# A change to a kernel

A Trainium2 kernel in raw Bass. Each change is traced through the code before it is run; then its result is given, and at the end why.

## The inputs

From the reference program:

~~~python
kernel_name = 'mk_early_fusion_embed_d1_tok_img256_r4_73974f'
~~~

The reference program's inputs, by name, type and shape:

~~~text
x: float32 [64, 64, 64, 3]
x_txt: int32 [64, 77]
L0_tok_fc0_w: float32 [3, 32]
L0_tok_fc0_b: float32 [32]
L0_tok_ln0_g: float32 [32]
L0_tok_ln0_b: float32 [32]
L0_tok_w1r: float32 [4, 32, 32, 12, 12]
L0_tok_w1i: float32 [4, 32, 32, 12, 12]
L0_tok_w2r: float32 [4, 32, 32, 12, 12]
L0_tok_w2i: float32 [4, 32, 32, 12, 12]
L0_tok_conv_w: float32 [4, 32, 32]
L0_tok_conv_b: float32 [4, 32]
L0_tok_ln_g: float32 [4, 32]
L0_tok_ln_b: float32 [4, 32]
L0_tok_fc1_w: float32 [32, 128]
L0_tok_fc1_b: float32 [128]
L0_tok_fc2_w: float32 [128, 64]
L0_tok_fc2_b: float32 [64]
L0_tok_fc3_w: float32 [64, 1]
L0_tok_fc3_b: float32 [1]
L0_txt_token_emb: float32 [8000, 64]
L0_txt_instr_emb: float32 [1024, 64]
L0_txt_arg_emb: float32 [1024, 64]
L0_txt_gamma: float32 [64]
L0_txt_beta: float32 [64]
L0_attn_W_qkv: float32 [192, 64]
L0_attn_W_proj: float32 [64, 64]
L0_attn_b_proj: float32 [64]
L0_attn_temperature: float32 [1]
L0_ffn_route_id: int32 [64]
L0_ffn_Wi: float32 [128, 64]
L0_ffn_bi: float32 [128]
L0_ffn_Wr: float32 [2, 16, 128, 128]
L0_ffn_br: float32 [2, 16, 128]
L0_ffn_Ws: float32 [2, 1, 128, 128]
L0_ffn_bs: float32 [2, 1, 128]
L0_ffn_Wo: float32 [64, 128]
L0_ffn_bo: float32 [64]
~~~

## The kernel

This version passes the check below. Parts that the changes do not touch are left out, as marked.

~~~python
import numpy as np
import concourse.bass as bass
from concourse import mybir
from contextlib import ExitStack, nullcontext
F32 = mybir.dt.float32
I32 = mybir.dt.int32
ALU = mybir.AluOpType
ACT = mybir.ActivationFunctionType
AX = mybir.AxisListType
IMGS, Y, X, C = 64, 64, 64, 32
PAIRS = IMGS // 2
KX, KYH = 12, 12
KY = 2 * KYH
MODES = KYH * KX
LAYERS = 4
CH = C // 2
STEM = 0
COUPLES = PAIRS // 2
TRIG = 2 * KX
EPS = 1e-5
TXT = 77
TOK = Y + TXT
TH = (TXT + 1) // 2
GATHERS = 8
XCH = 4
WCH = MODES // COUPLES
ROWBUFS = 6
def at_least(eng, sem, value):
    if isinstance(value, int) and value <= 0:
        return
    eng.wait_ge(sem, value)
def waits_apart(eng, passed):
    eng.sem_inc(passed, 1)
# ... lines 34 to 44 left out
def behind(i, p, j, lag, per):
    n, j = divmod(per * p + j - lag, per)
    i, p = i + n // 2, n % 2
    if isinstance(i, int) and not 0 <= i < COUPLES:
        return None
    return i, p, j
def token_network(nc, t, tokens):
    with ExitStack() as ctx:
        def sb(name, shape, dt=F32):
            return ctx.enter_context(nc.sbuf_tensor(name, shape, dt))
        def sem(name):
            return ctx.enter_context(nc.semaphore(name))
        h_dram = nc.dram_tensor("h_scratch", [PAIRS, 128, 16 * 128], F32).ap()
        g_dram = nc.dram_tensor("g_scratch", [KY, 2, IMGS, 2, 6 * CH * 2], F32).ap()
# ... lines 59 to 67 left out
        sq = [sb(f"sq{u}", [128, C + 1, 16]) for u in range(2)]
# ... lines 69 to 73 left out
        sums, root, inv, step = ([sb(f"{n}{h}", [128, 2, 16]) for h in range(2)] for n in ("sums", "root", "inv", "step"))
# ... lines 75 to 78 left out
        xin = [sb(f"xin{p}", [128, 2, 128]) for p in range(2)]
        spare = [tile[:].rearrange("p u c v r -> p (u c v r)") for tile in hp]
        by_pixel = lambda n: spare[1][:, 256 * n:256 * n + 256].rearrange("p (u k v r) -> p u k v r", u=2, k=XCH, v=2)
        xp, hx = [by_pixel(p) for p in range(2)], [by_pixel(2 + p) for p in range(2)]
        hxT = [spare[1][0:48, 1024 + 512 * h:1536 + 512 * h] for h in range(2)]
        asx = spare[0][:, 0:2 * KX * XCH * 2].rearrange("p (x k s) -> p x k s", k=XCH, s=2)
# ... lines 85 to 92 left out
        gbx = sb("gbx", [128, LAYERS, 2, C])
        dyi = sb("dyi", [128, 2, 32])
        ex = sb("ex", [128, 128])
        sgn = sb("sgn", [128, 1])
        side = sb("side", [128, 1])
        cw = sb("cw", [128, LAYERS, 2 * C])
        cwm = sb("cwm", [128, LAYERS, 2])
# ... lines 100 to 107 stand in the diff
        stem_gb = sb("stem_gb", [128, 4])
        fc1 = sb("fc1", [128, 128])
        fc1b = sb("fc1b", [128, 1])
        fc2 = sb("fc2", [128, 64])
        fc2b = sb("fc2b", [128, 1])
# ... lines 113 to 120 left out
        PAD = 64
        add = [a1[:, b, 0:PAD + TXT] for b in range(2)]
# ... lines 123 to 125 left out
        by_row = lambda flat: flat.rearrange("p (a n) -> p a n", n=64)
        a2_rows = [by_row(tile[:].rearrange("p u n -> p (u n)")) for tile in a2]
        rows1 = [(slice(0, C), by_row(a1[:].rearrange("p y n -> p (y n)"))), (slice(C, TH), a2_rows[0][:, 0:TH - C])]
        rows2 = [(slice(0, 9), a2_rows[0][:, 7:16]), (slice(9, 25), a2_rows[1]), (slice(25, TH), more)]
        ps = ctx.enter_context(nc.psum_tensor("ps", [128, 8, 512], F32))
# ... lines 131 to 137 stand in the diff
        a_ps = ps[:, 7, 0:8 * TRIG * 2]
        hx_ps, ax_ps, xk_ps = ps[0:48, 4, :], ps[:, 7, 0:XCH * TRIG * 2], ps[:, 7, 256:256 + MODES]
        xs_ps = ps[:, 5:7, 0:MODES]
        f1_ps, f2_ps, f3_ps = ps[:, 4:8, :], ps[:, 4:6, :], ps[:, 3, :]
        const_in = sem("const_in")
        late_in = sem("late_in")
        xin_ones = sem("xin_ones")
        small_step = sem("small_step")
        passed = sem("passed")
        zeroed = sem("zeroed")
        consts_ready = sem("consts_ready")
        xin_in = [sem(f"xin_in{p}") for p in range(2)]
        w_in = sem("w_in")
        w_mean = sem("w_mean")
        w_sub = sem("w_sub")
# ... lines 153 to 158 stand in the diff
        newton = sem("newton")
        dc_ready = sem("dc_ready")
        rstd_ready = sem("rstd_ready")
        norm_ready = sem("norm_ready")
        gain_ready = sem("gain_ready")
# ... lines 164 to 167 left out
        xp_in = [sem(f"xp_in{p}") for p in range(2)]
        hx_psr = sem("hx_psr")
# ... lines 170 to 172 left out
        a_psr = sem("a_psr")
# ... lines 174 to 195 left out
        txt_in = sem("txt_in")
        scan = sem("scan")
        idx_ready = sem("idx_ready")
        gathered = sem("gathered")
        tnorm = sem("tnorm")
# ... lines 201 to 211 stand in the diff
        def rank(s, g):
            return s * PAIRS + g
        def where(i, p, h, lag):
            c = behind(i, p, h, lag, 2)
            return c and (2 * c[0] + c[1], c[2])
# ... lines 217 to 220 left out
        def load_rows(eng, b, g, c):
            src = g_dram[:, c, bass.ds(2 * g, 2)].rearrange("k m b n -> k (m b n)")
            eng.dma_start(gin[64 * c:64 * c + KY].rearrange("k m s a c -> k (m s a c)"), src).then_inc(gt_in[b], 16)
            for n in range(2):
                eng.dma_start(gin[64 * c + 32:64 * c + 32 + KY, :, n].rearrange("k m a c -> k m (a c)"),
                              src.rearrange("k (m s n) -> k m s n", m=4, s=2)[:, :, 1 - n]).then_inc(gt_in[b], 16)
# ... lines 227 to 244 left out
        def _(sp):
            for dst, src in loads:
                sp.dma_start(dst[:], src[:]).then_inc(const_in, 16)
# ... lines 248 to 252 left out
            def load_xp(i, p):
                sp.dma_start(xp[p][:, :, 0:XCH - 1].rearrange("p u k v r -> p u (k v r)"), t["xp"][bass.ds(2 * i + p, 1)]
                             .rearrange("a p u n -> (a p) u n")).then_inc(xp_in[p], 16)
# ... lines 256 to 259 left out
            for dst, src in late_loads:
                sp.dma_start(dst[:], src[:]).then_inc(late_in, 16)
            for dst, name in ((state[:], "state"), (pos, "pos"), (txt_gb[:], "txt_gb")):
                sp.dma_start(dst, t[name]).then_inc(txt_in, 16)
            sp.wait_ge(zeroed, 1)
            def load_w(s, i):
                if not (isinstance(i, int) and i == 0 and isinstance(s, int) and s == 0):
# ... lines 267 to 279 left out
            def stem_step(i, p, h):
                g = 2 * i + p
                if behind(i, p, h, 0, 2):
                    if p == 0 and h == 0:
                        load_w(0, i)
                    if h == 1 and (nxt := behind(i, p, 0, -4, 2)):
                        sp.wait_ge(main_ready, 2 * rank(0, g) + 2)
                        waits_apart(sp, passed)
                        load_x(nxt[0], nxt[1])
                if h == 0 and not (isinstance(i, int) and g == 0) and behind(i, p, h, 0, 2) and (nxt := behind(i, p, h, -2, 2)):
                    sp.wait_ge(norm_ready, 4 * g)
                    waits_apart(sp, passed)
                    load_xp(nxt[0], nxt[1])
                if c := where(i, p, h, 3):
                    store_h(0, *c)
            each_step(sp, stem_step, 2, 2)
            def load_both(b, g):
                for c in range(2):
# ... lines 298 to 312 left out
            def layer_pass(s):
                between(s, False)
                def step(i, p, h):
# ... lines 316 to 318 left out
                    if nxt := where(i, p, h, -2):
                        sp.wait_ge(main_ready, 2 * rank(s, g) + h + 1)
# ... lines 321 to 331 left out
            def last_pass(s):
                between(s, True)
                def step(i, p, h):
                    g = 2 * i + p
                    if behind(i, p, h, 0, 2) and (nxt := where(i, p, h, -4)):
# ... lines 337 to 340 left out
                        sp.wait_ge(main_ready, 2 * rank(s, g) + h + 1)
# ... lines 342 to 356 left out
                    if isinstance(i, int) and i == COUPLES - 1 and p == 0 and h == 0:
# ... lines 358 to 361 left out
            with sp.Fori(1, LAYERS) as s:
                layer_pass(s)
            last_pass(LAYERS)
# ... lines 365 to 368 left out
        def _(pe):
            pe.wait_ge(const_in, NCONST)
            pe.wait_ge(consts_ready, CONSTS)
            def keep_awake(bank, columns, count):
                for _ in range(count):
                    if columns > 128:
                        moving = ident[:].unsqueeze(1).to_broadcast([128, columns // 128, 128])
                    else:
                        moving = ident[:, 0:columns]
# ... lines 378 to 391 stand in the diff
                if h == 0:
                    if is_last(s):
                        pe.wait_ge(zl_ready, 8 * g + 8)
                    else:
                        for c in range(2):
                            pe.wait_ge(zb_ready[c], rank(s, g) - PAIRS + 1)
                for u in range(2):
                    k = slice(64 * u, 64 * u + 2 * TRIG)
                    nc.tensor.matmul(main_ps(s, h, u), ex[k], zb[b][k, h, :],
                                     start=True, stop=False, skip_group_check=True, tile_position=(64 * u, 0))
            def conv(s, b, g, h):
                if is_last(s):
                    pe.wait_ge(h_in[b][h], 16 * ((LAYERS - 1) * PAIRS * (1 - b) + (g - b) // 2 + 1) if isinstance(g, int)
# ... lines 405 to 407 left out
                if isinstance(g, int) and g == 0 and h == 0:
                    pe.wait_ge(cw_ready, s)
                waits_apart(pe, passed)
                for r in range(8):
                    for u in range(2):
                        for m in range(2):
                            k = slice(64 * u, 64 * u + 64)
                            last = nc.tensor.matmul(main_ps(s, h, u)[64 * m:64 * m + 64, r:512:8],
                                                    hc[b][k, 8 * h + r, 64 * m:64 * m + 64], cwl[k],
                                                    start=False, stop=True, skip_group_check=True,
                                                    tile_position=(64 * u, 64 * m))
                last.then_inc(main_ready, 1)
# ... lines 420 to 427 left out
            def i1(s, g, first, end):
                if first == 0:
                    pe.wait_ge(gt_ready, rank(s, g) - PAIRS + 1)
                    pe.wait_ge(x_ready, PAIRS * s if isinstance(g, int) and g < 3 else rank(s, g) - 2)
# ... lines 432 to 436 left out
            def i1_last(b, g, h, e):
                if h == 0 and e == 0:
                    pe.wait_ge(gt_ready, rank(LAYERS, g) - PAIRS + 1)
# ... lines 440 to 445 left out
            def turn(s, b, g, h, k):
# ... lines 447 to 449 left out
                for a in range(4):
                    src = hp[b][:, :, :, :, 8 * h + 4 * k + a].rearrange("p u c v -> p (u c v)")
                    last = nc.tensor.transpose(t_mid[:, 128 * a:128 * a + 128], src, ident[:])
                last.then_inc(t_ready, 1)
            def turn_last(g, h, k):
                n = 4 * rank(LAYERS, g) + 2 * h
                pe.wait_ge(norm_ready, n + 2)
                pe.wait_ge(hc_ready, n + k)
                for a in range(4):
                    src = zt[h][:].rearrange("p u (n r) -> p (u n) r", r=8)[:, :, 2 * a + k]
                    last = nc.tensor.transpose(t_last[:, 128 * a:128 * a + 128], src, ident[:])
                last.then_inc(t_ready, 1)
            def f1(s, b, g, j):
# ... lines 463 to 465 left out
                for k in range(8):
                    for a in range(2):
                        for u in range(2):
                            row = 64 * a + 32 * u
                            last = nc.tensor.matmul(a_ps[row:row + 32, 2 * TRIG * k:2 * TRIG * k + 2 * TRIG],
                                                    hp[b][:, u, 8 * j + k].rearrange("p v r -> p (v r)"),
                                                    d1[:, a].rearrange("p x s -> p (x s)"),
                                                    start=True, stop=True, tile_position=(0, row))
                last.then_inc(a_psr, 1)
            def f2(s, b, g, m):
# ... lines 476 to 478 left out
                for a in range(6):
                    for c in range(2):
                        o = KY * (6 * m + a)
                        last = nc.tensor.matmul(x_ps[64 * c:64 * c + 64, o:o + KY],
                                                asb[b][:, KX * m + 2 * a + c].rearrange("y c s -> y (c s)"),
                                                cy[:], start=True, stop=True, tile_position=(0, 64 * c))
                if m == 1:
                    last.then_inc(x_psr, 1)
            def turn_x(b, g, h):
                pe.wait_ge(norm_ready, 4 * g + 2 * h + 2)
                at_least(pe, hx_ready, 2 * g + h)
                for r in range(8):
                    q, a = divmod(r, 4)
                    last = nc.tensor.matmul(hx_ps[32 * q:32 * q + 16, 128 * a:128 * a + 128],
                                            hx[b].rearrange("p u k v r -> p (u k v) r")[:, :, 8 * h + r], ident[:],
                                            start=True, stop=True, tile_position=(0, 32 * q))
                last.then_inc(hx_psr, 1)
            def channels_out(g, h):
                pe.wait_ge(hx_ready, 2 * g + h + 1)
                at_least(pe, hc_ready, 4 * g + 2 * h)
                for q in range(2):
                    k = slice(32 * q, 32 * q + 16)
                    nc.tensor.matmul(ps[:, 2 + q, :], f0x[k, 0, :], hxT[h][k], start=True, stop=True, tile_position=(32 * q, 0)
                                     ).then_inc(t_ready, 1)
            def f1_x(b, g):
                pe.wait_ge(norm_ready, 4 * g + 4)
                at_least(pe, xk_ready, g)
                for k in range(XCH):
                    for a in range(2):
                        for u in range(2):
                            row = 64 * a + 32 * u
                            last = nc.tensor.matmul(ax_ps[row:row + 32, 2 * TRIG * k:2 * TRIG * k + 2 * TRIG],
                                                    hx[b][:, u, k].rearrange("p v r -> p (v r)"),
                                                    d1[:, a].rearrange("p x s -> p (x s)"),
                                                    start=True, stop=True, tile_position=(0, row))
                last.then_inc(a_psr, 1)
            def f2_x(g):
                pe.wait_ge(a_ready, g + 1)
                for a in range(6):
                    for m in range(2):
                        for c in range(2):
                            row = 64 * m + 32 * c
                            last = nc.tensor.matmul(xk_ps[row:row + 2 * XCH, KY * a:KY * a + KY],
                                                    asx[:, KX * m + 2 * a + c].rearrange("y k s -> y (k s)"),
                                                    cy[:], start=True, stop=True, tile_position=(0, row))
                last.then_inc(xk_psr, 1)
            def modes_out(g):
                pe.wait_ge(xk_ready, g + 1)
                at_least(pe, x_ready, g)
                for m in range(2):
                    k = slice(64 * m, 64 * m + 32 + 2 * XCH)
                    last = nc.tensor.matmul(xs_ps[:, m, :], f0x[k, 1, :], xk[k], start=True, stop=True, tile_position=(64 * m, 0))
                last.then_inc(x_psr, 1)
            def stem():
# ... lines 533 to 550 left out
                pe.sem_inc(a_psr, 3 * PAIRS)
# ... lines 552 to 635 left out
            def fc1_rows(g, h, k):
                n = 4 * g + 2 * h + k
                pe.wait_ge(hc_ready, 4 * PAIRS * LAYERS + n + 1)
# ... lines 639 to 701 left out
        def _(act):
            act.wait_ge(const_in, NCONST)
            act.wait_ge(consts_ready, CONSTS)
            def square(s, g, h, u):
                q = 2 * rank(s, g) + h
                act.wait_ge(main_ready, q + 1)
                at_least(act, var_ready, 2 * q + u - 1)
                if is_last(s):
                    dst = sql[u][:, :, 0:C, :].rearrange("p v c r -> p v (c r)")
                else:
                    dst = sq[u][:, 0:C, :].rearrange("p (v c) n -> p v (c n)", v=2)
                nc.scalar.activation(dst, main_ps(s, h, u).rearrange("p (v n) -> p v n", v=2), ACT.Square
                                     ).then_inc(sq_ready, 1)
            def gelu(s, g, h, u):
                if u == 0 and h == 0:
                    act.wait_ge(a_psr, 4 * rank(s, g))
# ... lines 718 to 722 left out
            def hc_copy(s, g, h, k):
                if k == 0:
                    at_least(act, h_out[h], 16 * rank(s, g))
                act.wait_ge(t_ready, 4 * rank(s, g) + 2 * h + k + 1)
                dst = ho[h][:, 4 * k:4 * k + 4].rearrange("p a n -> p (a n)")
                if s is STEM:
                    nc.scalar.activation(dst, ps[:, 2 + k, :], ACT.Identity, bias=stem_gb[:, 1:2], scale=stem_gb[:, 0:1]
                                         ).then_inc(hc_ready, 1)
                else:
                    nc.scalar.copy(dst, t_mid).then_inc(hc_ready, 1)
            def stem_root(g, h):
                act.wait_ge(var_ready, 4 * g + 2 * h + 2)
                nc.scalar.activation(root[h][:], sums[h][:], ACT.Sqrt).then_inc(root_ready, 1)
            def affine(g, h, k):
                act.wait_ge(t_ready, 4 * rank(LAYERS, g) + 2 * h + k + 1)
                nc.scalar.activation(ho[h][:, 4 * k:4 * k + 4].rearrange("p a n -> p (a n)"), t_last, ACT.Identity,
                                     bias=lnp[:, 1:2], scale=lnp[:, 0:1]).then_inc(hc_ready, 1)
            def a_copy(s, b, g, j):
                act.wait_ge(a_psr, 4 * rank(s, g) + j + 1)
                nc.scalar.copy(asb[b][:, :, 8 * j:8 * j + 8, :].rearrange("p x g s -> p g x s"),
# ... lines 743 to 747 left out
            def x_copy(s, g):
                act.wait_ge(x_psr, rank(s, g) + 1)
                dst = xsb[:, :, bass.ds(2 * g, 2)]
                if s is STEM:
                    nc.scalar.activation(dst, xs_ps.rearrange("p m k -> p k m"), ACT.Copy, scale=stem_gb[:, 2:3]).then_inc(x_ready, 1)
                else:
                    nc.scalar.copy(dst, x_ps.rearrange("p (m k) -> p k m", m=2)).then_inc(x_ready, 1)
            def coefficients(s, g, n):
                if n == 0:
                    act.wait_ge(gt_in[0], 96 * (rank(s, g) - PAIRS + 1))
                dst, src = gt[0][:, :, :, n, :], gin[:, :, n].rearrange("k m a c -> k c m a")
                if n == 0:
                    nc.scalar.copy(dst, src)
                else:
                    nc.scalar.activation(dst, src, ACT.Copy, scale=side[:]).then_inc(gt_ready, 1)
            def hx_copy(g, h):
                act.wait_ge(hx_psr, 2 * g + h + 1)
                at_least(act, t_ready, 4 * g + 2 * h - 2)
                nc.scalar.copy(hxT[h], hx_ps).then_inc(hx_ready, 1)
            def ax_copy(g):
                act.wait_ge(a_psr, g + 1)
                at_least(act, xk_psr, g)
                nc.scalar.copy(asx.rearrange("p x k s -> p k x s"), ax_ps.rearrange("p (k x s) -> p k x s", k=XCH, s=2)
                               ).then_inc(a_ready, 1)
            def xk_copy(g):
                act.wait_ge(xk_psr, g + 1)
                at_least(act, x_psr, g)
                nc.scalar.copy(xk, xk_ps).then_inc(xk_ready, 1)
# ... lines 776 to 784 stand in the diff
                        stem_root(g, h)
                    if out:
                        hc_copy(STEM, *out, 1)
                    if h == 1 and (c := where(i, p, h, 2)):
                        ax_copy(c[0])
                    if c := where(i, p, h, 2):
                        hx_copy(*c)
                    if h == 0 and (c := where(i, p, h, 3)):
                        xk_copy(c[0])
                    if h == 1 and (c := where(i, p, h, 4)):
# ... lines 795 to 800 stand in the diff
                    if here:
                        square(s, here[0], 0, 0)
                    if older:
                        hc_copy(s, older[0], 1, 1)
                    if here:
                        square(s, here[0], 0, 1)
# ... lines 807 to 837 left out
            def mix(s):
                for e in range(KY // 2):
                    stored(act, s, e)
                    act.wait_ge(mix_ready, KY // 2 * (s - 1) + e + 1)
                    nc.scalar.copy(gs[e % ROWBUFS][:, :, 1], by_group(ps[:, 2 * (e % 4) + 1, 0:KX * C])).then_inc(gs_ready[1], 1)
# ... lines 843 to 847 left out
            def conv_weights(s):
                act.wait_ge(main_ready, 2 * PAIRS * s)
                nc.scalar.copy(cwl[:], cw[:, bass.ds(s - 1, 1)].rearrange("p a n -> p (a n)")).then_inc(cw_ready, 1)
# ... lines 851 to 874 left out
            act.sem_inc(hp_ready, 4 * PAIRS)
# ... lines 876 to 885 left out
            for h in range(2):
                act.wait_ge(h_out[h], 16 * PAIRS * LAYERS)
            last_pass(LAYERS)
        @block.vector
        def _(dve):
            def text_rows():
# ... lines 892 to 909 left out
                for half in range(2):
                    k, r, w = TH * half, slice(64 * half, 64 * half + 64), TH if half == 0 else TXT - TH
                    for m, src in enumerate((state[r, k:k + w], add[b][r, PAD + k:PAD + k + w], args[r, k:k + w])):
                        v.tensor_copy(idx[r, m, 0:w], src).then_inc(idx_ready, 1)
# ... lines 914 to 921 left out
            def text_sum():
                v, wide, link = nc.vector, [128, TH, 64], chained(0)
                dve.wait_ge(gathered, 16 * 3 * TH)
                for rows in (rows1, rows2):
                    link(*[v.tensor_tensor(emb[:, piece], emb[:, piece], tile, ALU.add) for piece, tile in rows])
                link(v.tensor_reduce(tstat[:], emb[:], axis=AX.X, op=ALU.add))
                link(v.tensor_scalar(tstat[:], tstat[:], 1.0 / 64, None, ALU.mult))
                link(v.tensor_tensor(emb[:], emb[:], tstat[:].unsqueeze(2).to_broadcast(wide), ALU.subtract))
            def text_squares():
                v, link = nc.vector, chained(TNORM - 8)
                link(*[v.tensor_tensor(tile, emb[:, piece], emb[:, piece], ALU.mult) for piece, tile in rows1])
                link(*[v.tensor_reduce(tstat[:, piece], tile, axis=AX.X, op=ALU.add) for piece, tile in rows1])
                link(v.tensor_scalar(tstat[:], tstat[:], 1.0 / 64, EPS, ALU.mult, ALU.add))
            def text_end(n):
                v, wide = nc.vector, [128, TH, 64]
                if n == 0:
                    dve.wait_ge(trstd_ready, 1)
                    v.tensor_tensor(emb[:], emb[:], tstat[:].unsqueeze(2).to_broadcast(wide), ALU.mult).then_inc(tnorm, 1)
                if n == 1:
                    dve.wait_ge(tnorm, TNORM - 2)
                    v.tensor_tensor(emb[:], emb[:], txt_gb[:, 0:1, :].to_broadcast(wide), ALU.mult).then_inc(tnorm, 1)
                if n == 2:
                    dve.wait_ge(tnorm, TNORM - 1)
                    v.tensor_tensor(emb[:], emb[:], txt_gb[:, 1:2, :].to_broadcast(wide), ALU.add).then_inc(tnorm, 1)
            for p in range(2):
                nc.vector.memset(xin[p][:], 1.0).then_inc(xin_ones, 1)
            dve.wait_ge(const_in, NCONST)
# ... lines 949 to 955 stand in the diff
                dve.wait_ge(small_step, 2 * n + 1)
                nc.vector.tensor_scalar(mean, mean, 1.0 / C, None, ALU.mult).then_inc(small_step, 1)
# ... lines 958 to 963 stand in the diff
            for u in range(2):
                nc.vector.memset(sq[u][:, C:C + 1, :], C * EPS).then_inc(consts_ready, 1)
                nc.vector.memset(sql[u][:, :, C:C + 1, :], C * EPS).then_inc(consts_ready, 1)
            nc.vector.tensor_scalar(stem_gb[:, 3:4], stem_gb[:, 3:4], float(Y * X), None, ALU.mult).then_inc(consts_ready, 1)
            for gain in (gbx[:, :, 0, :], lnp[:, 0:1], stem_gb[:, 0:1], stem_gb[:, 2:3]):
                nc.vector.tensor_scalar(gain, gain, float(np.sqrt(C)), None, ALU.mult).then_inc(consts_ready, 1)
            nc.vector.memset(ps[:, 4:8, :], 0.0).then_inc(consts_ready, 1)
            dve.wait_ge(consts_ready, CONSTS - 1)
            nc.vector.tensor_scalar(cb[:], cb[:], float(Y * X), None, ALU.mult).then_inc(consts_ready, 1)
            dve.wait_ge(consts_ready, CONSTS)
# ... lines 974 to 984 stand in the diff
                else:
                    dst, src = var[u][:], sq[u][:].rearrange("p c n -> p n c")
                nc.vector.tensor_reduce(dst, src, axis=AX.X, op=ALU.add).then_inc(var_ready, 1)
            def normalise(s, g, h, u):
                n = 4 * rank(s, g) + 2 * h + u
                dve.wait_ge(rstd_ready, n + 1)
                if is_last(s):
                    dve.wait_ge(t_ready, 2 * (2 * rank(s, g) + h) - 2)
                    by_px = lambda tile: tile.rearrange("p (v c r) -> p v c r", v=2, c=C)
                    scale = rstd[u][:].rearrange("p (v r) -> p v r", v=2).unsqueeze(2).to_broadcast([128, 2, C, 8])
                else:
                    at_least(dve, hp_ready, n - 3)
# ... lines 997 to 1002 stand in the diff
                dve.wait_ge(root_ready, q + 1)
                v.reciprocal(inv[h][:], root[h][:]).then_inc(newton, 1)
                dve.wait_ge(newton, 4 * q + 1)
                v.tensor_tensor(step[h][:], inv[h][:], inv[h][:], ALU.mult).then_inc(newton, 1)
                dve.wait_ge(newton, 4 * q + 2)
# ... lines 1008 to 1025 stand in the diff
                z = zt[h][:, u].rearrange("p (c n) -> p c n", c=C)
                dve.wait_ge(norm_ready, 4 * rank(s, g) + 2 * h + u + 1)
                nc.vector.tensor_tensor(z, z, channels(s, 0).unsqueeze(2).to_broadcast([128, C, 16]), ALU.mult
                                        ).then_inc(gain_ready, 1)
            def bias(s, g, h, u):
                z = zt[h][:, u].rearrange("p (c n) -> p c n", c=C)
                dve.wait_ge(gain_ready, 4 * rank(s, g) + 2 * h + u + 1)
                nc.vector.tensor_tensor(z, z, channels(s, 1).unsqueeze(2).to_broadcast([128, C, 16]), ALU.add
# ... lines 1034 to 1044 left out
            def coefficients(b, g):
                dve.wait_ge(gt_in[b], 48 * (g - b) + 96 + 96 * (LAYERS - 1) * PAIRS * (1 - b))
                for n in range(2):
                    dst, src = gt[b][:, :, :, n, :], gin[:, :, n].rearrange("k m a c -> k c m a")
                    if n == 0:
                        nc.vector.tensor_copy(dst, src)
                    else:
                        nc.vector.tensor_scalar(dst, src, side[:], None, ALU.mult).then_inc(gt_ready, 1)
            def w_sum(s, i):
                dve.wait_ge(w_in, 16 * (COUPLES * s + i + 1))
                if not (isinstance(i, int) and i == 0 and s is STEM):
                    dve.wait_ge(w_cent, COUPLES * s + i)
                nc.vector.tensor_reduce(wmean[:], wsb[:, bass.ds(i * WCH, WCH)],
# ... lines 1058 to 1073 stand in the diff
                    couple(step, i, 2)
                text_rows()
                with dve.Fori(2, COUPLES) as i:
                    couple(step, i, 2)
                couple(step, COUPLES, 2, 3)
            def layer(s):
                def even(i, p):
                    here, old = where(i, p, 0, 0), where(i, p, 0, 1)
                    if old:
                        normalise(s, *old, 0)
                        gain(s, *old, 0)
                        bias(s, *old, 0)
                    if here:
                        reduce(s, *here, 0)
# ... lines 1088 to 1091 left out
                    if here:
                        reduce(s, *here, 1)
                def odd(i, p):
# ... lines 1095 to 1099 left out
                    if here:
                        reduce(s, *here, 0)
# ... lines 1102 to 1137 left out
            def out_copy(g, h, b):
# ... lines 1139 to 1141 left out
                nc.vector.tensor_scalar(hst[b][:, 512 * h:512 * h + 512], f3_ps, fc3b[:], None, ALU.add).then_inc(hst_ready, 1)
# ... lines 1143 to 1156 left out
            nc.vector.tensor_scalar(xsb[:, 0, :], xsb[:, 0, :], stem_gb[:, 3:4], None, ALU.add).then_inc(dc_ready, 1)
            dve.sem_inc(gain_ready, 4 * PAIRS)
# ... lines 1159 to 1173 left out
        def _(pool):
            nc.gpsimd.memset(gin[:], 0.0).then_inc(zeroed, 1)
            pool.wait_ge(const_in, NCONST)
            pool.wait_ge(consts_ready, CONSTS)
            def rstds(s, g, h, u):
                pool.wait_ge(var_ready, 4 * rank(s, g) + 2 * h + u + 1)
                nc.gpsimd.tensor_tensor(rstd[u][:], var[u][:], mhalf[:], ALU.pow).then_inc(rstd_ready, 1)
            def w_centre(s, i):
# ... lines 1182 to 1187 left out
                nc.gpsimd.tensor_scalar(wmean[:], wmean[:], 1.0 / C, None, ALU.mult).then_inc(w_sub, 1)
# ... lines 1189 to 1193 left out
                nc.gpsimd.tensor_tensor(chunk[:, :, 0, :], chunk[:, :, 0, :], sgn[:].unsqueeze(2).to_broadcast([128, WCH, C]),
                                        ALU.mult).then_inc(w_cent, 1)
# ... lines 1196 to 1210 left out
            def gather(first, count):
                for k, c in [divmod(n, TH) for n in range(first, first + count)]:
                    dst = emb[:, c, :] if k == 0 else [tile[:, c - at.start, :] for at, tile in (rows1, rows2)[k - 1]
                                                       if at.start <= c < at.stop][0]
                    nc.gpsimd.indirect_dma_start(
                        out=dst, out_offset=None, in_=t[("token_emb", "instr_emb", "arg_emb")[k]],
                        in_offset=bass.IndirectOffsetOnAxis(ap=idx[:, k, c:c + 1], axis=0)).then_inc(gathered, 16)
            stem()
            pool.sem_inc(rstd_ready, 4 * PAIRS)
# ... lines 1220 to 1227 left out
HEADS, HD = 8, 8
# ... lines 1229 to 1231 left out
def attention_and_experts(nc, t, tokens, out):
    with ExitStack() as ctx:
        def sb(name, shape, dt=F32):
            return ctx.enter_context(nc.sbuf_tensor(name, shape, dt))
        def sem(name):
            return ctx.enter_context(nc.semaphore(name))
# ... lines 1238 to 1284 left out
        ps = ctx.enter_context(nc.psum_tensor("pst", [128, 8, 512], F32))
# ... lines 1286 to 1338 left out
        loads = [(ident, "ident"), (wk, "wk"), (wq, "wq"), (wv, "wv"), (hmask, "hmask"), (temp, "temp"), (mask, "mask")]
# ... lines 1340 to 1347 left out
        def _(sp):
            for dst, name in loads:
                sp.dma_start(dst[:], t[name]).then_inc(t_const, 16)
# ... lines 1351 to 1357 left out
            for dst, name in expert_loads:
                sp.dma_start(dst[:], t[name]).then_inc(t_experts, 16)
# ... lines 1360 to 1380 left out
        def _(pe):
            pe.wait_ge(t_const, 16 * len(loads))
# ... lines 1383 to 1441 left out
            def back_o(i, p):
                g = num(i, p)
                pe.wait_ge(osb_ready, g + 1)
                pe.wait_ge(q_ready, min(g + 3, PAIRS) if isinstance(g, int) else g + 3)
# ... lines 1446 to 1517 left out
        def _(act):
            act.wait_ge(t_zero, 4)
            act.wait_ge(t_const, 16 * len(loads))
# ... lines 1521 to 1593 left out
        def _(dve):
# ... lines 1595 to 1605 left out
            dve.wait_ge(t_const, 16 * len(loads))
            nc.vector.tensor_scalar(hmask[:], hmask[:], temp[:], None, ALU.mult).then_inc(t_setup, 1)
            def norm(x, n, sq, st, mu, va, chain, base, va_ready, g, free):
                wide = [128, 3, 64]
                nc.vector.tensor_reduce(st[:], x[:], axis=AX.X, op=ALU.add).then_inc(chain, 1)
                dve.wait_ge(chain, base + 4 * g + 1)
                nc.vector.tensor_scalar(mu[:], st[:], 1.0 / 64, None, ALU.mult).then_inc(chain, 1)
                dve.wait_ge(chain, base + 4 * g + 2)
                free()
                nc.vector.tensor_tensor(n[:], x[:], mu[:].unsqueeze(2).to_broadcast(wide), ALU.subtract).then_inc(chain, 1)
                dve.wait_ge(chain, base + 4 * g + 3)
                nc.vector.tensor_tensor(sq[:], n[:], n[:], ALU.mult).then_inc(chain, 1)
                dve.wait_ge(chain, base + 4 * g + 4)
                nc.vector.tensor_reduce(va[:], sq[:], axis=AX.X, op=ALU.add).then_inc(va_ready, 1)
            def norm_end(n, rs, rs_ready, n_ready, g):
                dve.wait_ge(rs_ready, 2 * g + 2)
                nc.vector.tensor_tensor(n[:], n[:], rs[:].unsqueeze(2).to_broadcast([128, 3, 64]), ALU.mult).then_inc(n_ready, 1)
# ... lines 1623 to 1629 left out
            def with_mask(i, p, b):
# ... lines 1631 to 1634 left out
                nc.vector.tensor_tensor(tile[:].rearrange("p (a h) k -> p a h k", a=2),
                                        s_ps.rearrange("p a (h k) -> p a h k", h=4),
                                        mask[:, b, :].unsqueeze(1).unsqueeze(1).to_broadcast([128, 2, 4, KEYS]),
                                        ALU.add).then_inc(sm_ready, 1)
            def row_max(i, p, b):
# ... lines 1640 to 1643 left out
                nc.vector.tensor_reduce(mx[n][:], sm[n][:], axis=AX.X, op=ALU.max).then_inc(mx_ready, 1)
            def o_norm(i, p):
                g = num(i, p)
                dve.wait_ge(o_psr, 3 * g + 3)
                sums = o_ps.rearrange("p (c d) -> p c d", d=HD + 1)
                nc.vector.reciprocal(rden[:], sums[:, :, HD]).then_inc(rden_ready, 1)
                dve.wait_ge(rden_ready, g + 1)
                at_least(dve, oT_psr, g)
                nc.vector.tensor_tensor(osb[:].rearrange("p b (h d) -> p (b h) d", h=HEADS),
                                        sums[:, :, 0:HD], rden[:].unsqueeze(2).to_broadcast([128, 3 * HEADS, HD]),
                                        ALU.mult).then_inc(osb_ready, 1)
# ... lines 1655 to 1709 left out
        def _(pool):
            pool.wait_ge(t_setup, 6)
            def power(va, rs, va_ready, rs_ready, i, p):
# ... lines 1713 to 1715 left out
                nc.gpsimd.tensor_scalar(va[:], va[:], 1.0 / 64, EPS, ALU.mult, ALU.add).then_inc(rs_ready, 1)
                pool.wait_ge(rs_ready, 2 * g + 1)
                nc.gpsimd.tensor_tensor(rs[:], va[:], mh[:], ALU.pow).then_inc(rs_ready, 1)
            def keys(i, p, m):
# ... lines 1720 to 1723 left out
                wide = [128, HEADS // 2, TOK]
                nc.gpsimd.tensor_tensor(km[p][:, m], kT[:, m:m + 1, :].to_broadcast(wide), hmask[:].unsqueeze(2).to_broadcast(wide),
                                        ALU.mult).then_inc(km_ready, 1)
# ... lines 1727 to 1756 left out
def layouts(inp):
    f = lambda k: np.asarray(inp[k])
    out = {}
    x = f("x").reshape(PAIRS, 2, 2, 8, 2, 2, X, 3)
    out["x"] = x.transpose(0, 4, 3, 5, 7, 2, 1, 6).reshape(PAIRS, 2, 48, 2, 128)
    out["xp"] = x.transpose(0, 1, 6, 4, 7, 5, 2, 3).reshape(PAIRS, 128, 2, 96)
    wr, wi = (np.concatenate([f("L0_tok_w1" + a), f("L0_tok_w2" + a)], axis=3)
              .reshape(LAYERS, C, C, KY, 6, 2).transpose(0, 5, 1, 4, 3, 2) for a in "ri")
    w = np.empty((LAYERS, 2, C, 2, 6, KY, 2, C), np.float32)
    w[:, :, :, 0, ..., 0, :], w[:, :, :, 0, ..., 1, :] = wr, wi
# ... lines 1767 to 1783 stand in the diff
            for b in range(2):
                for n in range(2):
                    f0x[32 * n + 8 * a + 2 * k + b, 0, a, :, b] = f4[k]
                    f0x[64 * n + 32 * a + 2 * k + b, 1, a, :, b] = f4[k]
    out["fc0x"] = f0x.reshape(128, 2, 4 * C)
    out["conv_b"] = np.tile(f("L0_tok_conv_b")[None], (64, 1, 1))
    g = np.concatenate([f("L0_tok_ln0_g")[None], f("L0_tok_ln_g")])
    b = np.concatenate([f("L0_tok_ln0_b")[None], f("L0_tok_ln_b")])
    out["lnp"] = np.tile(np.stack([g[-1], b[-1]], axis=-1), (4, 1))
    sg, sb_ = g[0], b[0]
    zero = np.zeros(64)
    out["stem_gb"] = np.stack([np.tile(np.repeat(sg, 2), 2), np.tile(np.repeat(sb_, 2), 2), np.tile(np.repeat(sg, 2), 2),
                               np.concatenate([np.stack([sb_, zero[0:C]], axis=1).reshape(64), zero])], axis=1)
    out["gbx"] = np.tile(np.stack([g, b], axis=1)[None, 0:LAYERS], (128, 1, 1, 1))
# ... lines 1798 to 1801 left out
    fc3 = np.zeros((2, 64, 32), np.float32)
    for y in range(2):
        fc3[y, :, y] = f("L0_tok_fc3_w")[:, 0]
    out["fc3_w"] = fc3.reshape(128, 32)
    out["fc3_b"] = np.repeat(f("L0_tok_fc3_b")[:, None], 128, axis=0)
# ... lines 1807 to 1869 left out
~~~

## The check

Each version is built for the chip and then run in the instruction-level simulator with its race detector on. The run must end, and the outputs must be finite and agree with the reference within bounds. A version can fail by a data race, a semaphore race, a deadlock, NaN or inf, wrong values, a read of memory that it has not written, or a refusal by the build. The simulator fills memory that was never written with NaN and refuses most reads of bytes that still belong to an earlier tile. The race detector takes semaphore waits and drains, with what follows from them, as order. Queue order serves between TensorE's matmuls and transposes, except in the row-tile case below; on another engine it does not order a compute instruction's write after an earlier compute instruction's read, whatever the distance. It also counts as data races, when nothing orders them, two engines on one PSUM bank and 32-partition quadrant, reads included; two matmuls from different row tiles of one tiling mode into one bank and quadrant; and two Pool instructions in which different Q7 cores both read or both write the same 16 partitions, the cores being counted from each operand's start partition. A wait on an engine's compute instruction covers its earlier compute instructions. Most reads of SBUF or PSUM bytes last written under another tensor's name are refused, padding included.

## Change 1, to the kernel above

~~~diff
--- before.py
+++ after.py
@@ -100,8 +100,13 @@
         cwl = sb("cwl", [128, 2 * C])
         cb = sb("cb", [64, LAYERS, C])
         cbm = sb("cbm", [64, LAYERS])
-        f0 = sb("f0", [128, C, 16])
-        f0m = sb("f0m", [128, 16])
+        wgram = sb("wgram", [128, 1 + XCH, C])
+        wgm = sb("wgm", [128, 1 + XCH])
+        gprod = sb("gprod", [128, XCH, C])
+        gram = sb("gram", [128, XCH])
+        pick = sb("pick", [128, XCH + 32])
+        quad = sb("quad", [128, 2, XCH, 16])
+        prod = [sb(f"prod{h}", [128, 2, XCH, 16]) for h in range(2)]
         f0x = sb("f0x", [128, 2, 4 * C])
         f0xm = sb("f0xm", [128, 4, 2])
         lnp = sb("lnp", [128, 2])
@@ -131,7 +136,9 @@
         def is_last(s):
             return isinstance(s, int) and s == LAYERS
         def main_ps(s, h, u):
-            return ps[:, u if isinstance(s, int) and s in (STEM, LAYERS) else 2 * h + u, :]
+            return ps[:, u if is_last(s) else 2 * h + u, :]
+        def quad_ps(h):
+            return ps[:, h, 0:128]
         t_mid, t_last = ps[:, 4, :], ps[:, 2, :]
         z_mid, z_last = [ps[:, 5 + c, :] for c in range(2)], [ps[:, 6 + c, 0:128] for c in range(2)]
         x_ps = ps[:, 6, 0:2 * MODES]
@@ -153,6 +160,7 @@
         w_cent = sem("w_cent")
         cw_ready = sem("cw_ready")
         main_ready = sem("main_ready")
+        prod_ready = sem("prod_ready")
         sq_ready = sem("sq_ready")
         var_ready = sem("var_ready")
         root_ready = sem("root_ready")
@@ -201,11 +209,11 @@
         trstd_ready = sem("trstd_ready")
         txt_out = sem("txt_out")
         block = ctx.enter_context(nc.Block())
-        loads = [(f0, t["fc0"]), (f0x, t["fc0x"]), (cb, t["conv_b"]), (cw, t["conv_w"]), (gbx, t["gbx"]), (lnp, t["lnp"]), (stem_gb, t["stem_gb"]),
+        loads = [(wgram, t["fc0g"]), (pick, t["pick"]), (f0x, t["fc0x"]), (cb, t["conv_b"]), (cw, t["conv_w"]), (gbx, t["gbx"]), (lnp, t["lnp"]), (stem_gb, t["stem_gb"]),
                  (ident, t["ident"]), (d1, t["d1"]), (cy, t["cy"])]
         late_loads = [(dyi, t["dyi"]), (ex, t["ex"]), (sgn, t["sgn"]), (side, t["side"]), (fc1, t["fc1_w"]), (fc1b, t["fc1_b"]),
                       (fc2, t["fc2_w"]), (fc2b, t["fc2_b"]), (fc3, t["fc3_w"]), (fc3b, t["fc3_b"])]
-        CONSTS = 19
+        CONSTS = 20
         TNORM = 16
         NCONST = 16 * len(loads)
         NLATE = 16 * len(late_loads)
@@ -378,14 +386,11 @@
                     nc.tensor.matmul(bank[:, 0:columns], ident[:], moving, start=True, stop=True)
             def widen_stem(p, i, h):
                 q = 2 * (2 * i + p) + h
-                at_least(pe, sq_ready, 2 * q)
+                at_least(pe, prod_ready, q - 1)
                 if h == 0:
                     pe.wait_ge(xin_in[p], 32 * (i + 1))
-                for u in range(2):
-                    k = slice(64 * u, 64 * u + 64)
-                    last = nc.tensor.matmul(main_ps(STEM, h, u), xin[p][k, h, :], f0[k].rearrange("k c n -> k (c n)"),
-                                            start=True, stop=True, tile_position=(64 * u, 0))
-                last.then_inc(main_ready, 1)
+                nc.tensor.matmul(quad_ps(h), xin[p][:, h, :], quad[:].rearrange("k u a n -> k (u a n)"), start=True, stop=True
+                                 ).then_inc(main_ready, 1)
             def widen(s, b, g, h):
                 q = 2 * rank(s, g) + h
                 pe.wait_ge(norm_ready, 2 * q if is_last(s) else 2 * q - 2)
@@ -776,9 +781,6 @@
             def stem():
                 def step(i, p, h):
                     g, out = 2 * i + p, where(i, p, h, 3)
-                    if behind(i, p, h, 0, 2):
-                        square(STEM, g, h, 0)
-                        square(STEM, g, h, 1)
                     if out:
                         hc_copy(STEM, *out, 0)
                     if behind(i, p, h, 0, 2):
@@ -795,6 +797,7 @@
                         x_copy(STEM, c[0])
                 each_step(act, step, 2, 2)
                 act.sem_inc(a_ready, 3 * PAIRS)
+                act.sem_inc(sq_ready, 4 * PAIRS)
             def layer(s):
                 def even(i, p):
                     here, old, older, nxt = (where(i, p, 0, lag) for lag in (0, 2, 4, -2))
@@ -949,7 +952,7 @@
             small = [(cb[:], cbm[:], [64, LAYERS, C]),
                      (cw[:, 0:LAYERS - 1].rearrange("p l (c v) -> p l v c", v=2), cwm[:, 0:LAYERS - 1], [128, LAYERS - 1, 2, C]),
                      (cw[:, LAYERS - 1].rearrange("p (v c) -> p v c", v=2), cwm[:, LAYERS - 1], [128, 2, C]),
-                     (f0[:].rearrange("p c n -> p n c"), f0m[:], [128, 16, C]),
+                     (wgram[:], wgm[:], [128, 1 + XCH, C]),
                      (f0x[:].rearrange("p w (a c b) -> p (w a) b c", a=2, b=2), f0xm[:], [128, 4, 2, C])]
             for n, (tile, mean, shape) in enumerate(small):
                 nc.vector.tensor_reduce(mean, tile, axis=AX.X, op=ALU.add).then_inc(small_step, 1)
@@ -958,6 +961,19 @@
                 dve.wait_ge(small_step, 2 * n + 2)
                 nc.vector.tensor_tensor(tile, tile, mean.unsqueeze(len(shape) - 1).to_broadcast(shape), ALU.subtract
                                         ).then_inc(consts_ready, 1)
+            dve.wait_ge(consts_ready, len(small))
+            steps = 2 * len(small)
+            nc.vector.tensor_tensor(gprod[:], wgram[:, 1:1 + XCH], wgram[:, 0:1].to_broadcast([128, XCH, C]), ALU.mult
+                                    ).then_inc(small_step, 1)
+            dve.wait_ge(small_step, steps + 1)
+            nc.vector.tensor_reduce(gram[:], gprod[:], axis=AX.X, op=ALU.add).then_inc(small_step, 1)
+            dve.wait_ge(small_step, steps + 2)
+            nc.vector.tensor_tensor(gram[:], gram[:], pick[:, 32:32 + XCH], ALU.add).then_inc(small_step, 1)
+            dve.wait_ge(small_step, steps + 3)
+            wide = [128, 2, XCH, 16]
+            nc.vector.tensor_tensor(quad[:], gram[:].unsqueeze(1).unsqueeze(3).to_broadcast(wide),
+                                    pick[:, 0:32].rearrange("p (u n) -> p u n", u=2).unsqueeze(2).to_broadcast(wide), ALU.mult
+                                    ).then_inc(consts_ready, 1)
             nc.vector.memset(mhalf[:], -0.5).then_inc(consts_ready, 1)
             for p in range(2):
                 nc.vector.memset(xp[p][:, :, XCH - 1], 1.0).then_inc(consts_ready, 1)
@@ -974,11 +990,6 @@
             def reduce(s, g, h, u):
                 n = 4 * rank(s, g) + 2 * h + u
                 dve.wait_ge(sq_ready, n + 1)
-                if s is STEM:
-                    at_least(dve, root_ready, 2 * g + h - 1)
-                    dst, src = sums[h][:, u], sq[u][:].rearrange("p c n -> p n c")
-                    nc.vector.tensor_reduce(dst, src, axis=AX.X, op=ALU.add).then_inc(var_ready, 1)
-                    return
                 at_least(dve, rstd_ready, n - 1)
                 if is_last(s):
                     dst, src = var[u][:].rearrange("p (v r) -> p v r", v=2), sql[u][:].rearrange("p v c r -> p v r c")
@@ -997,6 +1008,23 @@
                     by_px = lambda tile: tile.rearrange("p (c n) -> p c n", c=C)
                     scale = rstd[u][:].unsqueeze(1).to_broadcast([128, C, 16])
                 nc.vector.tensor_tensor(by_px(zt[h][:, u]), by_px(main_ps(s, h, u)), scale, ALU.mult).then_inc(norm_ready, 1)
+            def by_input(tile, h):
+                return tile.rearrange("p u k v r -> p u (k v) r")[:, :, :, 8 * h:8 * h + 8]
+            def quad_form(i, p, h):
+                g = 2 * i + p
+                q = 2 * g + h
+                if h == 0:
+                    dve.wait_ge(xp_in[p], 16 * (i + 1))
+                dve.wait_ge(main_ready, q + 1)
+                nc.vector.tensor_tensor(prod[h][:].rearrange("p u k (v r) -> p u (k v) r", v=2),
+                                        quad_ps(h).rearrange("p (u k r) -> p u k r", u=2, r=8), by_input(xp[p], h), ALU.mult
+                                        ).then_inc(prod_ready, 1)
+                dve.wait_ge(prod_ready, q + 1)
+                at_least(dve, root_ready, q - 1)
+                nc.vector.tensor_reduce(sums[h][:], prod[h][:].rearrange("p u k n -> p u n k"), axis=AX.X, op=ALU.add
+                                        ).then_inc(var_ready, 1)
+                dve.wait_ge(var_ready, 2 * q + 1)
+                nc.vector.tensor_scalar(sums[h][:], sums[h][:], C * EPS, None, ALU.max).then_inc(var_ready, 1)
             def stem_scale(g, h):
                 q = 2 * g + h
                 v = nc.vector
@@ -1008,18 +1036,17 @@
                 v.scalar_tensor_tensor(step[h][:], step[h][:], -0.5, sums[h][:], ALU.mult, ALU.mult).then_inc(newton, 1)
                 dve.wait_ge(newton, 4 * q + 3)
                 v.scalar_tensor_tensor(inv[h][:], step[h][:], 1.5, inv[h][:], ALU.add, ALU.mult).then_inc(newton, 1)
-            def stem_normalise(i, p, h, u):
+            def stem_normalise(i, p, h):
                 g = 2 * i + p
-                if u == 0:
-                    dve.wait_ge(newton, 4 * (2 * g + h) + 4)
-                    if h == 0:
-                        dve.wait_ge(xp_in[p], 16 * (i + 1))
-                        at_least(dve, a_psr, g - 1)
-                        at_least(dve, hx_psr, 2 * (g - 1))
-                part = (slice(None), u, slice(None), slice(None), slice(8 * h, 8 * h + 8))
-                nc.vector.tensor_tensor(hx[p][part], xp[p][part],
-                                        inv[h][:, u].rearrange("p (v r) -> p v r", v=2).unsqueeze(1).to_broadcast([128, XCH, 2, 8]),
-                                        ALU.mult).then_inc(norm_ready, 1)
+                dve.wait_ge(newton, 4 * (2 * g + h) + 4)
+                if h == 0:
+                    at_least(dve, a_psr, g - 1)
+                    at_least(dve, hx_psr, 2 * (g - 1))
+                for u in range(2):
+                    part = (slice(None), u, slice(None), slice(None), slice(8 * h, 8 * h + 8))
+                    nc.vector.tensor_tensor(hx[p][part], xp[p][part],
+                                            inv[h][:, u].rearrange("p (v r) -> p v r", v=2).unsqueeze(1)
+                                            .to_broadcast([128, XCH, 2, 8]), ALU.mult).then_inc(norm_ready, 1)
             def channels(s, which):
                 return gbx[:, bass.ds(s, 1), which, :].rearrange("p a c -> p (a c)")
             def gain(s, g, h, u):
@@ -1058,16 +1085,14 @@
                                         axis=AX.X, op=ALU.add).then_inc(w_mean, 1)
             def stem():
                 def step(i, p, h):
-                    g, old = 2 * i + p, behind(i, p, h, 1, 2)
+                    old = behind(i, p, h, 1, 2)
                     here = behind(i, p, h, 0, 2)
                     if old:
                         o = 2 * old[0] + old[1]
                         stem_scale(o, old[2])
-                        for u in range(2):
-                            stem_normalise(old[0], old[1], old[2], u)
+                        stem_normalise(*old)
                     if here:
-                        for u in range(2):
-                            reduce(STEM, g, h, u)
+                        quad_form(i, p, h)
                     if p == 0 and h == 1 and here:
                         w_sum(STEM, i)
                 for i in range(2):
@@ -1767,17 +1792,24 @@
     w[:, :, :, 1, ..., 0, :], w[:, :, :, 1, ..., 1, :] = wi, wr
     out["w"] = w.reshape(LAYERS, 128, MODES, 2, C)
     cw = np.zeros((2, C, 2, LAYERS, C, 2), np.float32)
-    fc0 = np.zeros((2, 64, C, 2, 8), np.float32)
+    fc0g = np.zeros((2, 64, 1 + XCH, C), np.float32)
+    pick = np.zeros((2, 64, XCH + 32), np.float32)
     for v in range(2):
         cw[:, :, v, :, :, v] = f("L0_tok_conv_w").transpose(2, 0, 1)
         for r in range(8):
-            fc0[:, 6 * r + 3 * v:6 * r + 3 * v + 3, :, v, r] = f("L0_tok_fc0_w")
-    fc0[:, 48] = f("L0_tok_fc0_b")[:, None, None]
+            fc0g[:, 6 * r + 3 * v:6 * r + 3 * v + 3, 0] = f("L0_tok_fc0_w")
+            for u in range(2):
+                pick[u, 6 * r + 3 * v:6 * r + 3 * v + 3, 16 * u + 8 * v + r] = 1
+    fc0g[:, 48, 0] = f("L0_tok_fc0_b")
+    pick[0, 48, 0:16] = pick[1, 48, 16:32] = 1
+    pick[:, 48, 32 + XCH - 1] = C * EPS
     cw = cw.reshape(128, LAYERS, C, 2)
     out["conv_w"] = np.concatenate([cw[:, 0:LAYERS - 1], cw[:, LAYERS - 1:].transpose(0, 1, 3, 2).reshape(128, 1, C, 2)],
                                    axis=1).reshape(128, LAYERS, 2 * C)
-    out["fc0"] = fc0.reshape(128, C, 16)
     f4 = np.concatenate([f("L0_tok_fc0_w"), f("L0_tok_fc0_b")[None]])
+    fc0g[:, :, 1:] = f4
+    out["fc0g"] = fc0g.reshape(128, 1 + XCH, C)
+    out["pick"] = pick.reshape(128, XCH + 32)
     f0x = np.zeros((128, 2, 2, C, 2), np.float32)
     for k in range(XCH):
         for a in range(2):
~~~

### Trace

1. The hunks in order.
- SBUF: `f0`, `f0m` go; `wgram` [128,5,32], `wgm`, `gprod`, `gram`, `pick` [128,36], `quad` [128,2,4,16], `prod[h]` arrive.
- `main_ps` drops the STEM case; `quad_ps(h)` is `ps[:, h, 0:128]`, banks 0 and 1.
- New semaphore `prod_ready`.
- `loads` grows to 11 entries; `CONSTS` 19 to 20.
- `widen_stem`: one K=128 matmul into `quad_ps(h)`, gated by `prod_ready`.
- ACT stem: both `square` calls go; `sem_inc(sq_ready, 4 * PAIRS)` is added.
- `small`: `wgram` replaces `f0`; a chain builds `gprod`, `gram`, `quad`.
- `reduce` loses its STEM branch; `quad_form` is added; `stem_normalise` loops over u and loses the `xp_in` wait.
- Host layouts: `fc0g`, `pick`.

2. `consts_ready`. Before: 5 from `small`, 1 `mhalf`, 2 `xp` memsets, 4 `sq`/`sql`, 1 `stem_gb`, 4 gains, 1 `ps` memset, 1 `cb`: 19. The `quad` product adds one: 20, equal to `CONSTS`. `wait_ge(consts_ready, len(small))` at 5 is met by the five subtractions alone, all on DVE and issued before it. `NCONST` follows `len(loads)`.

3. Setup chain. `small_step` is 10 after the loop; `steps` = 10; waits 11, 12, 13 each follow the producing instruction, including the in-place add on `gram` after the reduce. `wgm` [128,5] unsqueezed at axis 2 broadcasts to [128,5,32]. `pick[:, 32:36]` matches `gram` [128,4]. All operands start at partition 0. PE reads `quad` after `wait_ge(consts_ready, CONSTS)`. `wgram` and `pick` are written whole by DMA under their own names.

4. Arithmetic. Partition row 6r+3v+j of half u holds centred weight row j in slot 0; row 48 holds the bias; slots 1..4 hold centred `f4`. So `gram[row, a]` = G[j,a], and row 48 gives G[3,a] plus C·EPS at a=3. `quad[k,u,a,n]` masks by `pick` column 16u+8v+r, with row 48 selected for all n of its own u. The old `fc0[:, 6r+3v.., :, v, r]` used the same row and column map with k slice 64u, so the matmul gives column (u,a,v,r) = Σ_j x_j G[j,a] + G[3,a]. Rows 49..63 of `xin` hold 1.0 from the memset and meet zero `pick` rows. Multiplied by xp_a (xp_3 = 1) and summed over a, this is Σ_c (centred output)² + C·EPS, the old `sums`. The index of `sums[h][:, u, n]` stays n = 8v+r. `xp` layout: axes (pair, img, X, axis 4, channel, axis 5, axis 2, axis 3) give u = axis 4, v = axis 5, 16 = (h = axis 2, r = axis 3); `x` gives u, (r,v,channel), h, (img,X). They agree. Rounding in fp32 is of order 1e-7 of the terms, floored by the `max` at 3.2e-4.

5. Shapes in `quad_form`. Output `p u (k v) r` = [128,2,8,8]; `quad_ps` split u=2, r=8 gives k=8; `by_input`: k stride 32, v stride 16 with count 2, mergeable, [128,2,8,8]. One PSUM input only. Three free dims. Reduce source [128,2,16,4] into [128,2,16]. The matmul has N=128, start=True, inside one bank.

6. Banks 0 and 1. PE q waits `prod_ready >= q-1`, meaning products 0..q-2 are done; q-2 read the same bank h. q=0,1: no wait; q=2: 1; q=63: 62. DVE reads after `main_ready >= q+1`. PE writing q+1 uses the other bank. `main_ready` still gets one increment per q. Other stem banks are 2 to 7. The stem's `keep_awake` calls and order are in lines left out.

7. `var_ready` and `sums`. Two increments per q as before: reduce gives 2q+1, `max` gives 2q+2; `stem_root` waits `4g+2h+2` = 2q+2. Is `sums[h]` rewritten under a reader? The reduce of q overwrites sums of q-2. ACT's read: `root_ready >= q-1` covers it. DVE's read in `stem_scale(q-2)` (third newton step): followed by `wait_ge(newton, 4q'+3)`, in the step before. Closed.

8. `prod[h]` rewrite. The product of q writes `prod[h]`, read by the reduce of q-2. DVE waited `var_ready >= 2(q-2)+1` right after that reduce, so the read is complete. First trips have no earlier reader.

9. `root[h]` rewrite by ACT. `stem_root(q)` waits `var_ready >= 2q+2`, the `max` of q, which covers earlier DVE instructions, among them the reciprocal of q-2.

10. Removed `xp_in` wait. `quad_form(i,p,0)` carries it with the same value 16(i+1), one step before `stem_normalise` of that g, on the same engine. Reload of `xp`: at step (g, h=0) SP waits `norm_ready >= 4g` and loads for g+1 into the buffer of g-1. 4g covers both normalises of g-1, and the last of these is issued after both `quad_form` of g-1, so the new readers are covered. Deadlock? `quad_form(g,0)` needs the load issued at SP step (g-1,0), which needs norm of g-2 done; DVE issues normalise (g-2,1) in step (g-1,0), earlier. Earlier SP steps precede it with stores of lag 3, older work. For g=0 and 1 the initial loads are in lines left out; g=1 is excluded from the loop load (`g == 0` test), so it comes from the preload, in lines not printed. The wait is now met one step sooner; a preload placed before the SP loop depends on nothing in the DVE stem. The k=3 plane is the memset covered by `consts_ready`.

11. Waits lost with `square`. ACT loses `main_ready >= q+1` and `var_ready >= 2q+u-1`. The step now opens with `hc_copy(STEM, out, 0)`, which has its own `h_out` and `t_ready` waits. `stem_root` has its own. The semaphore question: `act.sem_inc(sq_ready, 128)` after the stem. The first waiter is DVE `reduce(1,0,0,0)`, `sq_ready >= 129`; only ACT increments it, 128 from the sequencer then 1 from the first square, and no wait lies at or below 128. The bulk increment sits beside `sem_inc(a_ready, ...)` and precedes all squares in ACT's stream. No earlier in-flight increments exist on that semaphore.

12. Layer 1 entering bank 0/1. `widen` waits `norm_ready >= 2q-2` with q=64: 126, the normalises up to q=62, which follow `quad_form(63)`? DVE order: step 63 does normalise(62) then `quad_form(63)`. So 126 covers `quad_form(62)` on bank 0, but widen q=64 writes banks 0 and 1 (2h+u), and bank 1 is read by `quad_form(63)`. It also waits `zb_ready`, which follows the spectral mix of the whole stem, hence x_ready of g=31, a_psr, `f1_x` waiting `norm_ready >= 4g+4` = 128 on PE itself. That PE wait at 128 covers `quad_form(63)`. First `square` of layer 1 writes `sq[u]`, whose only earlier write is the memset plane C, disjoint.

13. Weighing. Counts, indices and the new hazards on `prod`, `sums`, `xp` and banks 0/1 each close on a printed line. The riskiest new access is the PE write into `quad_ps(h)` against the DVE read two steps back, closed by `at_least(pe, prod_ready, q - 1)`. Remaining doubt lies in unprinted stem lines and numerical margin. The version is expected to pass.

Verdict before the run: it passes the check (chance of passing: 77 in 100).

### Result

The version passed the check. It also gave the right result on a Trainium2 chip.

## Why change 1 passed

A near version failed with a data race:

~~~text
PsumBankConflict: PSUM bank conflict (core 0): DVE READ(ps) and the earlier PE WRITE(ps) both use PSUM bank 0, partitions 0-31, and nothing orders them: the earlier instruction is PE instruction #3 and engine DVE is only synchronized with PE instructions through #2.
Prior Instruction I-1213 :  PE Matmult out=[dt.float32@ps_set+64:[[4096, 128], [1, 64]]] in=[dt.float32@quad_set:[[64, 64], [1, 64]], dt.float32@xin0_set+128:[[256, 64], [1, 128]]] start_tensor_calc=True stop_tensor_calc=True tile_size=(64, 128) tile_position=(0, 0) 
[cut]
~~~

From that version to this one (the hunks that bear on the fault; 11 others are left out):

~~~diff
--- before.py
+++ after.py
@@ -139,5 +139,5 @@
             return ps[:, u if is_last(s) else 2 * h + u, :]
         def quad_ps(h):
-            return ps[:, 0:2, 64 * h:64 * h + 64]
+            return ps[:, h, 0:128]
         t_mid, t_last = ps[:, 4, :], ps[:, 2, :]
         z_mid, z_last = [ps[:, 5 + c, :] for c in range(2)], [ps[:, 6 + c, 0:128] for c in range(2)]
@@ -391,9 +390,6 @@
                 if h == 0:
                     pe.wait_ge(xin_in[p], 32 * (i + 1))
-                for u in range(2):
-                    k = slice(64 * u, 64 * u + 64)
-                    last = nc.tensor.matmul(quad_ps(h)[:, u, :], xin[p][k, h, :], quad[k].rearrange("k a n -> k (a n)"),
-                                            start=True, stop=True, tile_position=(64 * u, 0))
-                last.then_inc(main_ready, 1)
+                nc.tensor.matmul(quad_ps(h), xin[p][:, h, :], quad[:].rearrange("k u a n -> k (u a n)"), start=True, stop=True
+                                 ).then_inc(main_ready, 1)
             def widen(s, b, g, h):
                 q = 2 * rank(s, g) + h
@@ -1020,11 +1018,11 @@
                 dve.wait_ge(main_ready, q + 1)
                 nc.vector.tensor_tensor(prod[h][:].rearrange("p u k (v r) -> p u (k v) r", v=2),
-                                        quad_ps(h).rearrange("p u (k r) -> p u k r", r=8), by_input(xp[p], h), ALU.mult
+                                        quad_ps(h).rearrange("p (u k r) -> p u k r", u=2, r=8), by_input(xp[p], h), ALU.mult
                                         ).then_inc(prod_ready, 1)
                 dve.wait_ge(prod_ready, q + 1)
                 at_least(dve, root_ready, q - 1)
                 nc.vector.tensor_reduce(sums[h][:], prod[h][:].rearrange("p u k n -> p u n k"), axis=AX.X, op=ALU.add
-                                        ).then_inc(quad_sum, 1)
-                dve.wait_ge(quad_sum, q + 1)
+                                        ).then_inc(var_ready, 1)
+                dve.wait_ge(var_ready, 2 * q + 1)
                 nc.vector.tensor_scalar(sums[h][:], sums[h][:], C * EPS, None, ALU.max).then_inc(var_ready, 1)
             def stem_scale(g, h):
~~~

The weak place is the hand-over of PSUM banks 0 and 1 between `widen_stem` on TensorE and `quad_form` on VectorE. The Trainium skill's page "PSUM — Partial Sum Buffer" states the rule: two engines on one bank and quadrant collide even at disjoint columns.

`at_least(pe, prod_ready, q - 1)` lets the matmul of q run beside the product of q-1. That is safe only because `quad_ps(h)` is `ps[:, h, 0:128]`, one bank per h. The last reader of that bank, q-2, is what the wait covers. The single matmul over `"k u a n -> k (u a n)"` puts both u in that bank.

The near version had `ps[:, 0:2, 64 * h:64 * h + 64]`, so both h shared both banks. I-1213 writes `ps_set+64` from `xin0_set+128` at tile (0, 0): q=1, u=0, columns 64 to 127 of bank 0. Its wait value is 0, so nothing holds it. The DVE instruction is cut from the message, but the message has DVE synchronized with PE only through #2, the matmul before I-1213. That matches `main_ready >= 1`, the wait in front of the product of q=0, which reads columns 0 to 63 of that bank.

The original kernel also shared banks 0 and 1 across h; there `at_least(pe, sq_ready, 2 * q)` waited for every earlier square. The near version on a chip: not run.

The trace in hindsight. The forecast was right. Step 6 decided it: bank h is reused every second q, `prod_ready >= q - 1` covers the reader q-2, and the write of q+1 goes to the other bank. Step 13 named that access as the riskiest; the near version failed at the same hand-over, against the read one step back rather than two.

Left-out lines carried parts of several steps: step 4 (`load_x` filling only rows 0 to 47), step 6 (`keep_awake` banks), step 10 (preload of `xp`), step 11 (no other wait on `sq_ready`) and step 12 (the stem's call of `f1_x` for g=31). The pass settles these for the checker; the numerical margin of the Gram form held in the simulator and on the chip.

To carry over. When a change loosens TensorE's wait so that it runs one step ahead of a PSUM reader, check that consecutive steps use different banks (or quadrants), since different columns of one bank do not separate them. Run the first two trips by hand, where the wait value is 0 or less and is skipped.
